# A change to a kernel

A Trainium2 kernel in Tile for eight cores. Each change is traced through the code before it is run; then its result is given, and at the end why.

## The inputs

From the reference program:

~~~python
kernel_name = 'mk_adaln_d1_jaxref_r4_1ace7e'
~~~

The reference program's inputs, by name, type and shape, before any split over the cores:

~~~text
L0_attn_hidden_states: bfloat16 [4, 512, 1024]
L0_attn_in_proj_w: bfloat16 [1024, 4096]
L0_attn_conv_w: bfloat16 [2048, 4]
L0_attn_conv_b: bfloat16 [2048]
L0_attn_x_proj_w: bfloat16 [96, 2048]
L0_attn_dt_proj_w: bfloat16 [2048, 64]
L0_attn_dt_bias: bfloat16 [2048]
L0_attn_A_log: bfloat16 [2048, 16]
L0_attn_D_param: bfloat16 [2048]
L0_attn_out_proj_w: bfloat16 [1024, 2048]
L0_attn_dt_ln_w: bfloat16 [64]
L0_attn_B_ln_w: bfloat16 [16]
L0_attn_C_ln_w: bfloat16 [16]
L0_ffn_W_res: bfloat16 [16, 1024]
L0_ffn_W_pre: bfloat16 [4, 1024]
L0_ffn_W_post: bfloat16 [4, 1024]
L0_ffn_H_res_base: bfloat16 [4, 4]
L0_ffn_H_pre_base: bfloat16 [4]
L0_ffn_H_post_base: bfloat16 [4]
L0_ffn_gate: bfloat16 [1]
L0_ffn_W_branch: bfloat16 [256, 256]
L0_c: bfloat16 [4, 1024]
L0_wmod: bfloat16 [1024, 6144]
~~~

## The kernel

This version passes the check below. Parts that the changes do not touch are left out, as marked.

~~~python
import concourse.bass as bass
import concourse.tile as tile
from concourse import mybir
from concourse.libnrt import PhysicalAddress, get_dma_mask_from_physical, logical_to_physical_core_id
from concourse.masks import make_identity
F32 = mybir.dt.float32
BF = mybir.dt.bfloat16
A = mybir.AluOpType
AF = mybir.ActivationFunctionType
AX = mybir.AxisListType
ET = mybir.EngineType
GROUPS = [list(range(8))]
P = 128
L = 512
NT = 4
H = 1024
KH = 8
ND = 8
N = 16
R = 64
ORDER = (1, 4, 5, 2, 6, 3, 7)
LEAD = 9
NDA = 5
PIECES = (6, 1, 1)
# ... lines 25 to 37 left out
def _phys(arm, logical):
    return logical_to_physical_core_id(logical, arm.node_id_4, trn_type="TRN2")
def kernel(tc, ins, outs):
    nc = tc.nc
    with tc.manual_schedule(engines={ET.PE, ET.Activation, ET.DVE, ET.Pool, ET.SP}):
        _body(tc, nc, ins, outs[0])
def _body(tc, nc, ins, out):
    x_d = ins["L0_attn_hidden_states"]
    def pool(name, **kw):
        return tc.sbuf_pool(name=name, bufs=1, **kw)
    with pool("const") as cp, tc.psum_pool(name="psum", bufs=1) as pp:
        xc = cp.tile([P, ND, L], BF, name="xc")
        sz = cp.tile([P, ND, L], BF, name="sz")
        woT = cp.tile([P, 16, H], BF, name="woT")
        yall = [cp.tile([P, 2, n, 256], BF, name=f"y{k}") for k, n in enumerate(PIECES)]
        ysall = [cp.tile([P, 2, n, 256], BF, name=f"ys{k}") for k, n in enumerate(PIECES)]
        where = {i: (k, i - sum(PIECES[:k])) for k, n in enumerate(PIECES) for i in range(sum(PIECES[:k]), sum(PIECES[: k + 1]))}
        modT = cp.tile([P, 8, 6], F32, name="modT")
        mods = cp.tile([P, 8, 6], F32, name="mods")
        AT = cp.tile([P, ND, N], F32, name="AT")
        w24T = cp.tile([P, KH, 24], BF, name="w24T")
        w24m = cp.tile([P, KH, 24], BF, name="w24m")
        wb = cp.tile([P, 2, 256], BF, name="wb")
        xtl = cp.tile([P, 2, H], BF, name="xtl")
        base = cp.tile([P, 24], F32, name="base")
        b24 = cp.tile([P, 24], F32, name="b24")
        gcol = cp.tile([P, 2], F32, name="gcol")
        Ddiag = cp.tile([P, ND, P], BF, name="Ddiag")
        gaD = cp.tile([P, KH, P], BF, name="gaD")
        hT = cp.tile([P, KH, L], BF, name="hT")
        wzB = cp.tile([P, KH, 768], BF, name="wzB")
        dpT = cp.tile([R, ND * P], BF, name="dpT")
        snT = cp.tile([R, L], BF, name="snT")
        bcT = cp.tile([16, L], BF, name="bcT")
        sn = cp.tile([P, NT, 96], BF, name="sn")
        cols = cp.tile([P, 24], F32, name="cols")
        cb1b = cp.tile([P, H], BF, name="cb1b")
        sbb = cp.tile([P, H], BF, name="sbb")
        gbb = cp.tile([P, H], BF, name="gbb")
        ident = cp.tile([P, P], BF, name="ident")
        mhalf = cp.tile([P, 8], F32, name="mhalf")
        def psmm(shape, dtype=F32):
            return pp.tile(shape, dtype, name="mm", tag="mm", bufs=3)
        def rsqrt(ap_, n):
            nc.gpsimd.tensor_tensor(out=ap_, in0=ap_, in1=mhalf[:, 0:n], op=A.pow)
        with pool("phase_a") as ap:
            x_sb = ap.tile([P, NT, H], BF, name="x_sb")
            c_sb = ap.tile([4, H], BF, name="c_sb")
            wmod = ap.tile([P, KH, 768], BF, name="wmod")
            wx = ap.tile([P, KH, 1024], BF, name="wx")
            wzA = ap.tile([P, KH, 256], BF, name="wzA")
            cw = ap.tile([P, ND, 4], BF, name="cw")
            rows = ap.tile([24, P], BF, name="rows")
            alog = ap.tile([P, ND, N], BF, name="alog")
            xpw = ap.tile([96, 1024], BF, name="xpw")
            dpw = ap.tile([P, ND, R], BF, name="dpw")
            lnw = ap.tile([P, 96], BF, name="lnw")
            w24 = ap.tile([24, H], BF, name="w24")
            bs = ap.tile([P, 25], BF, name="bs")
# ... lines 97 to 117 left out
            sc32 = ap.tile([P, KH, 4], F32, name="sc32")
            sc = ap.tile([P, KH, 2, 4], BF, name="sc")
            nc.scalar.activation(out=sc32[:], in_=cps[:], func=AF.Silu)
            xh = ap.tile([P, NT, H], BF, name="xh")
            agg = ap.tile([P, NT, 2], F32, name="agg")
            rst = ap.tile([P, NT], F32, name="rst")
            for t in range(NT - 1):
                st = ap.tile([P, 2, 6], F32, name="st", bufs=2)
# ... lines 126 to 131 left out
            asum = ap.tile([P, 3], F32, name="asum")
# ... lines 133 to 139 left out
            xpad = ap.tile([P, ND, L + 3], BF, name="xpad")
            nc.gpsimd.memset(xpad[:, :, 0:3], 0.0)
            nmr = ap.tile([P, NT], F32, name="nmr")
            nc.vector.tensor_mul(out=nmr[:], in0=agg[:, :, 0], in1=rst[:])
            nc.vector.tensor_scalar(out=nmr[:], in0=nmr[:], scalar1=-1.0, scalar2=None, op0=A.mult)
            def xhat(t):
                if t < 3:
                    nc.vector.tensor_scalar(out=xh[:, t, :], in0=x_sb[:, t, :], scalar1=agg[:, t, 0:1], scalar2=rst[:, t : t + 1], op0=A.subtract, op1=A.mult)
                else:
                    nc.scalar.activation(out=xh[:, t, :], in_=x_sb[:, t, :], func=AF.Identity, scale=rst[:, t : t + 1], bias=nmr[:, t : t + 1])
# ... lines 150 to 163 left out
            mlo = ap.tile([P, 6, 4], F32, name="mlo")
            mhi = ap.tile([P, 6, 4], F32, name="mhi")
# ... lines 166 to 176 left out
            gate_d = nc.dram_tensor("mods_copy", [P, 24], F32)
# ... lines 178 to 196 left out
            ca1 = cp.tile([P, 8], F32, name="ca1")
            cb1 = cp.tile([P, 8], F32, name="cb1")
            nc.vector.tensor_scalar(out=ca1[:], in0=mv[:, 8:16], scalar1=1.0, scalar2=None, op0=A.add)
            tps = []
            for kk in range(2):
                tp = pp.tile([P, 4, L], BF, name="db", tag="db", bufs=2)
# ... lines 203 to 217 left out
            warm_s = ap.tile([P, 1], F32, name="warm_s")
            nc.scalar.activation(out=warm_s[:], in_=mhalf[:, 0:1], func=AF.Silu)
            gg = cp.tile([P, 2, 8], F32, name="gg")
            gs = cp.tile([P, 2, 8], F32, name="gs")
            xpT = ap.tile([P, ND, 96], BF, name="xpT")
            sps = pp.tile([P, NT, 96], F32, name="yps", tag="yps", bufs=1)
            def xproj(i):
                for t in range(NT):
                    nc.tensor.matmul(sps[:, t, :], xc[:, i, t * P : (t + 1) * P], xpT[:, i, :], start=(i == 0 and t == 0), stop=(i == ND - 1 and t == NT - 1))
            def silu_x(i, src):
                nc.scalar.activation(out=xc[:, i, :], in_=src[:], func=AF.Silu, bias=cols[:, i : i + 1])
            def zproj_mm(i, ks=range(KH), ps=None):
                w, o = (wzA, i * P) if i < 2 else (wzB, (i - 2) * P)
                if ps is None:
                    ps = psmm([P, L])
                for k in ks:
                    nc.tensor.matmul(ps[:], w[:, k, o : o + P], hT[:, k, :], start=(k == 0), stop=(k == KH - 1))
                return ps
            def zproj(i):
                ps = zproj_mm(i)
                nc.scalar.activation(out=sz[:, i, :], in_=ps[:], func=AF.Silu)
            def pdb(shape, dtype):
                return pp.tile(shape, dtype, name="db", tag="db", bufs=2)
            def inproj(ps, i, ks):
                for k in ks:
                    nc.tensor.matmul(ps[:], wx[:, k, i * P : (i + 1) * P], hT[:, k, :], start=(k == 0), stop=(k == KH - 1))
# ... lines 244 to 249 left out
            cwf = ap.tile([P, ND, 4], F32, name="cwf")
            nc.vector.tensor_copy(out=cwf[:], in_=cw[:])
            rp = pp.tile([P, 24], BF, name="db", tag="db", bufs=2)
            nc.tensor.transpose(rp[:], rows[:], ident[0:24, 0:24])
            nc.vector.tensor_copy(out=cols[:], in_=rp[:])
            c7 = ap.tile([P, 2, 4, P], BF, name="c7")
# ... lines 256 to 273 left out
            for i in range(7):
                if i not in pss:
                    pss[i] = pdb([P, L], F32) if i == 3 else psmm([P, L])
                    inproj(pss[i], i, range(KH))
                ps = pss[i]
                nc.scalar.copy(out=xpad[:, i, 3:], in_=ps[:])
                if i < ND - 2:
                    acc = ap.tile([P, L], F32, name="acc", bufs=3)
# ... lines 282 to 291 left out
            HL = L // 2
            hv = (slice(0, HL), slice(HL, L))
            p7 = [psmm([P, HL]), pdb([P, HL], F32)]
            def in7(q):
                for k in range(KH):
                    nc.tensor.matmul(p7[q][:], wx[:, k, 7 * P : 8 * P], hT[:, k, hv[q]], start=(k == 0), stop=(k == KH - 1))
                nc.scalar.copy(out=xpad[:, 7, 3 + q * HL : 3 + (q + 1) * HL], in_=p7[q][:])
            def conv_pe(i, sl, ps):
                for k in range(4):
                    nc.tensor.matmul(ps[:], c7[:, i - 6, k, :], xpad[:, i, k + sl.start : k + sl.stop], start=(k == 0), stop=(k == 3))
            def silu_pe(i, sl, ps):
                nc.scalar.activation(out=xc[:, i, sl], in_=ps[:], func=AF.Silu, bias=cols[:, i : i + 1])
# ... lines 304 to 331 left out
            smine = [ap.tile([P, NT, c.stop - c.start], F32, name=f"smine{e}") for e, c in enumerate(parts)]
            sother = [ap.tile([P, NT, c.stop - c.start], F32, name=f"sother{e}") for e, c in enumerate(parts)]
# ... lines 334 to 352 left out
            warm = ap.tile([P, 1], F32, name="warm")
            nc.scalar.activation(out=warm[:], in_=mhalf[:, 0:1], func=AF.Softplus)
            z2 = pp.tile([P, L], F32, name="yps", tag="yps", bufs=1)
            ssm = ap.tile([P, NT, 96], F32, name="ssm")
            ssq = ap.tile([P, NT, 96], F32, name="ssq")
            ssw = ap.tile([P, NT, 64], F32, name="ssw")
            sswh = cp.tile([P, NT, 32], F32, name="sswh")
            rr = ap.tile([P, NT], F32, name="rr")
            rr2 = cp.tile([P, 2, NT], F32, name="rr2")
            lo, hi = slice(0, 64), slice(64, 96)
            def wrow(c):
                return lnw[:, c].unsqueeze(1).to_broadcast([P, NT, c.stop - c.start])
# ... lines 365 to 371 left out
            nc.vector.tensor_add(out=ssm[:, :, hi], in0=smine[1][:], in1=sother[1][:])
            nc.vector.tensor_mul(out=ssw[:, :, lo], in0=ssm[:, :, lo], in1=wrow(lo))
            nc.vector.tensor_mul(out=ssq[:, :, hi], in0=ssm[:, :, hi], in1=ssm[:, :, hi])
            nc.vector.tensor_mul(out=sswh[:], in0=ssm[:, :, hi], in1=wrow(hi))
            nc.vector.tensor_reduce(out=rr2[:].rearrange("p g t -> p t g"), in_=ssq[:, :, hi].rearrange("p t (g n) -> p t g n", n=16), axis=AX.X, op=A.add)
            nc.vector.tensor_tensor(out=sn[:, :, lo], in0=ssw[:, :, lo], in1=rr[:].unsqueeze(2).to_broadcast([P, NT, 64]), op=A.mult)
            nc.vector.tensor_scalar(out=rr2[:], in0=rr2[:], scalar1=1.0 / 16, scalar2=1e-6, op0=A.mult, op1=A.add)
            for g in range(2):
                rsqrt(rr2[:, g, :], 4)
            tp = psmm([P, L], BF)
            for t in range(NT):
                nc.tensor.transpose(tp[0:64, t * P : (t + 1) * P], sn[:, t, 0:64], ident[:])
            nc.vector.tensor_copy(out=dpT[:], in_=dpp[0:R, :])
            nc.vector.tensor_copy(out=snT[:], in_=tp[0:64, :])
            zproj_mm(1, range(6, 8), z1)
            def norm_bc(g):
                c = slice(64 + 16 * g, 80 + 16 * g)
                nc.vector.tensor_tensor(out=sn[:, :, c], in0=sswh[:, :, 16 * g : 16 * g + 16], in1=rr2[:, g, :].unsqueeze(2).to_broadcast([P, NT, 16]), op=A.mult)
            norm_bc(0)
        with pool("phase_s", reuse_waits="tile") as sp:
            dt = sp.tile([P, ND, L], F32, name="dt")
            uT = sp.tile([P, ND, NT, P], BF, name="uT")
            Bd = sp.tile([P, N, NT, P], BF, name="Bd")
            Cb = sp.tile([P, N, L], BF, name="Cb")
            dAs = [sp.tile([P, 2, L], F32, name=f"dA{q}") for q in range(NDA)]
            def dtproj_mm(i):
                ps = psmm([P, L])
                nc.tensor.matmul(ps[:], dpT[:, i * P : (i + 1) * P], snT[:], start=True, stop=True)
                return ps
            def dtproj(i, ps=None):
                if ps is None:
                    ps = dtproj_mm(i)
                nc.scalar.activation(out=dt[:, i, :], in_=ps[:], func=AF.Softplus, bias=cols[:, 8 + i : 9 + i])
            def make_u(i, eng):
                u = sp.tile([P, L], BF, name="u", bufs=1)
                eng.tensor_tensor(out=u[:], in0=dt[:, i, :], in1=xc[:, i, :], op=A.mult)
                return u
            def make_uT(i, u, copy):
                tp = psmm([P, NT, P], BF)
                for t in range(NT):
                    nc.tensor.transpose(tp[:, t, :], u[:, t * P : (t + 1) * P], ident[:])
                copy(out=uT[:, i], in_=tp[:])
            def make_Bd(n, eng):
                eng.tensor_tensor(
                    out=Bd[:, n], in0=ident[:].unsqueeze(1).to_broadcast([P, NT, P]),
                    in1=sn[:, :, 64 + n : 65 + n].to_broadcast([P, NT, P]), op=A.mult,
                )
            for q in range(NDA):
                nc.gpsimd.memset(dAs[q][:, :, 0:1], 0.0)
            dtproj(0)
            zproj_mm(2, range(3), z2)
            make_Bd(0, nc.vector)
            norm_bc(1)
            u0 = make_u(0, nc.vector)
            tp = psmm([P, L], BF)
            for t in range(NT):
                nc.tensor.transpose(tp[0:16, t * P : (t + 1) * P], sn[:, t, 80:96], ident[:])
            zproj_mm(2, range(3, 4), z2)
            nc.vector.tensor_copy(out=bcT[:], in_=tp[0:16, :])
            make_uT(0, u0, nc.vector.tensor_copy)
            zproj_mm(2, range(4, 7), z2)
            make_Bd(1, nc.vector)
            cdram = nc.dram_tensor("c_rows", [N, L], BF)
            bs2 = sp.tile([P, 24], BF, name="bs2")
            nc.sync.dma_start(out=cdram[:, :], in_=bcT[:])
            for q in range(4):
                nc.sync.dma_start(
                    out=Cb[:, q * 4 : (q + 1) * 4, :],
                    in_=cdram[q * 4 : (q + 1) * 4, :].partition_broadcast(P),
                )
            nc.sync.dma_start(out=wb[:], in_=ins["L0_ffn_W_branch"][:, :].rearrange("(k p) c -> p k c", p=P))
            nc.sync.dma_start(out=bs2[:, 0:16], in_=ins["L0_ffn_H_res_base"][:, :].flatten().partition_broadcast(P))
            nc.sync.dma_start(out=bs2[:, 16:20], in_=ins["L0_ffn_H_pre_base"][:].partition_broadcast(P))
            nc.sync.dma_start(out=bs2[:, 20:24], in_=ins["L0_ffn_H_post_base"][:].partition_broadcast(P))
            nc.sync.dma_start(out=xtl[:], in_=x_d[0, bass.ds(ht, 256), :].rearrange("(t p) h -> p t h", p=P))
            for n in range(2, 12):
                make_Bd(n, nc.gpsimd)
            wos = {}
            def load_wo(k):
                wo = sp.tile([P, 2048], BF, name="wo", bufs=2)
                wos[k] = wo
                nc.sync.dma_start(out=wo[:], in_=ins["L0_attn_out_proj_w"][k * P : (k + 1) * P, :])
            def wo_part(k, q):
                ps = psmm([P, 4, P])
                for e in range(4):
                    dti = q * 4 + e
                    nc.tensor.matmul(ps[:, e, :], wos[k][:, dti * P : (dti + 1) * P], gaD[:, k, :], start=True, stop=True)
                at(cnt + 2, lambda: nc.scalar.copy(out=woT[:, q * 4 : q * 4 + 4, k * P : (k + 1) * P], in_=ps[:]))
            def bcast_vec(col, dst, bias=0.0):
                for q in range(2):
                    ps = psmm([P, 512])
                    for e in range(4):
                        k = q * 4 + e
                        nc.tensor.matmul(ps[:, e * P : (e + 1) * P], col[:, k : k + 1].to_broadcast([P, P]), ident[:], start=True, stop=True)
                    at(cnt + 1 + q, lambda q=q, ps=ps: nc.scalar.copy(out=dst[:, q * 512 : (q + 1) * 512], in_=ps[:]))
            load_wo(0)
            load_wo(1)
            cbf = sp.tile([P, 3, 8], BF, name="cbf")
            held = {}
            def held_start(t, q):
                if (t, q) == (1, 1):
                    ps = pp.tile([P, 2, L], F32, name="db", tag="db", bufs=2)
                    held[t, q] = ps[:, 0, :]
                else:
                    ps = psmm([P, L])
                    held[t, q] = ps[:]
                nc.tensor.matmul(held[t, q], ident[:], xtl[:, t, q * 512 : (q + 1) * 512], start=True, stop=False)
            def held_mm(t, q, d, stop=False):
                h, i = divmod(d, ND)
                k, i = where[i]
                src = yall[k][:, h, i, t * P : (t + 1) * P]
                nc.tensor.matmul(held[t, q], src, woT[:, d, q * 512 : (q + 1) * 512], start=False, stop=stop)
            dA_chunks, dB_chunks, dC_chunks = ([d for d in range(16) if where[d % ND][0] == k] for k in range(3))
            todo = []
            for t, q in ((0, 0), (0, 1), (1, 0)):
                todo.append(lambda t=t, q=q: held_start(t, q))
                for d in dA_chunks:
                    todo.append(lambda t=t, q=q, d=d: held_mm(t, q, d))
            def exchange(src, dst):
                with tc.collective(replica_groups=GROUPS, shared_outs=[dst[:]], sems=1, alternate_barrier_sems=True) as cc:
                    (rs,) = cc.sems
                    for arm in tc.SwitchCoreId([ET.Pool], n=128):
                        me = arm.logical
                        hf = me % 2
                        tr = []
                        taken = 0
                        for m in (me, me ^ 1):
                            ph = _phys(arm, m)
                            free = get_dma_mask_from_physical(arm.pa.phys, ph) & ~taken
                            eng = [e for e in range(16) if free >> e & 1][:8]
                            assert len(eng) == 8
                            mask = sum(1 << e for e in eng)
                            taken |= mask
                            pa = PhysicalAddress.from_phys(ph)
                            tr.append(
                                bass.RemoteDMATransfer(
                                    dma_engine_mask=mask, srcs=[src[:, m % 2]],
                                    dsts=[bass.Dst(dst[:, hf], rid=pa.rid, pnc=pa.pnc, write_sem=rs.sem)],
                                    alu_op=bass.HOSTGEN_ALU_COPY,
                                )
                            )
                        cc.remote_dma_fused(tr)
                    cc.wait_inc(rs, 16, acquire=[dst[:]])
            ypss = {}
            pend = []
            acts = {}
            def at(c, fn):
                acts.setdefault(c, []).append(fn)
            def db_mm(db, i, n, q):
                for t in range(NT):
                    nc.tensor.matmul(db[:, q, t * P : (t + 1) * P], uT[:, i, t, :], Bd[:, n, t, :], start=True, stop=True)
            def finish_unit(unit):
                i, n2, g = unit
                if n2 == 0:
                    ypss[i] = pp.tile([P, L], F32, name="yps", tag="yps", bufs=1)
                    nc.tensor.matmul(ypss[i][:], Ddiag[:, i, :], xc[:, i, :], start=True, stop=False)
                for q in range(2):
                    nc.tensor.matmul(ypss[i][:], ident[:], g[:, q, :], start=False, stop=(n2 == N // 2 - 1 and q == 1))
                if n2 == N // 2 - 1:
                    k, e = where[i]
                    ys = ysall[k][:, :, e, :]
                    yt = ypss[i]
                    gate.append((i, ys, yt))
            def gate_y():
                i, ys, yt = gate.pop(0)
                nc.vector.tensor_tensor(
                    out=ys, in0=yt[:].rearrange("p (a b) -> p a b", a=2),
                    in1=sz[:, i, :].rearrange("p (a b) -> p a b", a=2), op=A.mult,
                )
                k, e = where[i]
                if e == PIECES[k] - 1:
                    exchange(ysall[k], yall[k])
            gate = []
            LAG = 4
            gated = False
            cnt = 0
            us = {}
            for i in range(ND):
                for n2 in range(N // 2):
                    dA = dAs[cnt % NDA]
                    if cnt == 5:
                        for c2 in range(5, 8):
                            for q2 in range(2):
                                n = c2 * 2 + q2
                                nc.scalar.activation(out=dAs[c2 % NDA][:, q2, 1:], in_=dt[:, i, 1:], func=AF.Exp, scale=AT[:, i, n : n + 1])
                    if cnt == 6:
                        us[1] = make_u(1, nc.vector)
                    db = pp.tile([P, 2, L], F32, name="db", tag="db", bufs=2)
                    for q in range(2):
                        n = n2 * 2 + q
                        if cnt == 0 and q:
                            nc.scalar.copy(out=sz[:, 1, :], in_=z1[:])
                        if cnt not in (5, 6, 7):
                            nc.scalar.activation(out=dA[:, q, 1:], in_=dt[:, i, 1:], func=AF.Exp, scale=AT[:, i, n : n + 1])
                        if cnt == 0 and q:
                            db1 = pp.tile([P, 2, L], F32, name="db", tag="db", bufs=2)
                        db_mm(db1 if cnt == 0 and q else db, i, n, q)
                    if gate:
                        gate_y()
                        gated = True
                    hs = sp.tile([P, 2, L], BF, name="hs", bufs=4)
                    for sl in ((slice(0, 1), slice(1, 2)) if cnt == 0 else (slice(0, 2),)):
                        if cnt == 0 and sl.start:
                            db = db1
                        nc.vector.tensor_tensor_scan(
                            out=hs[:, sl].rearrange("p a b -> p (a b)"), data0=dA[:, sl].rearrange("p a b -> p (a b)"),
                            data1=db[:, sl].rearrange("p a b -> p (a b)"), initial=0.0, op0=A.mult, op1=A.add,
                        )
                    g = sp.tile([P, 2, L], BF, name="g", bufs=4)
                    on_dve = cnt in (2, 63)
                    (nc.vector if on_dve else nc.gpsimd).tensor_tensor(out=g[:], in0=hs[:], in1=Cb[:, n2 * 2 : n2 * 2 + 2, :], op=A.mult)
                    pend.append((i, n2, g))
                    if cnt in (5, 6):
                        for j in ((1, 2, 3, 4, 5), (6, 7))[cnt - 5]:
                            dtproj(j, pre.get(j))
                    if gated:
                        gated = False
                    elif cnt != 5:
                        while len(pend) > (LAG if cnt < 58 else 3):
                            finish_unit(pend.pop(0))
                    if cnt == 0:
                        zproj_mm(2, range(7, 8), z2)
                    if cnt in (0, 1):
                        for n in range(12 + 2 * cnt, 14 + 2 * cnt):
                            make_Bd(n, nc.gpsimd)
                    if cnt == 2:
                        nc.scalar.copy(out=sz[:, 2, :], in_=z2[:])
                    if cnt == 4:
                        pre = {j: dtproj_mm(j) for j in (1, 2, 3)}
                    if cnt == 6:
                        make_uT(1, us[1], nc.vector.tensor_copy)
                    if 7 <= cnt < 17:
                        j = (cnt - 7) // 2 + 3
                        if cnt % 2:
                            zt = zproj_mm(j, range(4))
                        else:
                            zproj_mm(j, range(4, 8), zt)
                            at(cnt + 2, lambda j=j, zt=zt: nc.scalar.copy(out=sz[:, j, :], in_=zt[:]))
                    if cnt == 19:
                        nc.scalar.activation(out=sz[:, 1:8, :], in_=sz[:, 1:8, :], func=AF.Silu)
                    if n2 == 0 and 0 < i < ND - 1:
                        us[i + 1] = make_u(i + 1, nc.gpsimd)
                    if n2 == 4 and 0 < i < ND - 1:
                        make_uT(i + 1, us[i + 1], lambda out, in_: at(cnt + 3, lambda: nc.scalar.copy(out=out, in_=in_)))
                    for fn in acts.pop(cnt, ()):
                        fn()
                    if 20 <= cnt < 52:
                        k, q = divmod(cnt - 20, 4)
                        wo_part(k, q)
                        if q == 3 and k + 2 < KH:
                            load_wo(k + 2)
                    if i == 1 and n2 == 1:
                        nc.gpsimd.tensor_copy(out=base[:], in_=bs2[:])
                        nc.vector.tensor_copy(out=cbf[:, 0, :], in_=cb1[:])
                        nc.vector.tensor_copy(out=cbf[:, 1, :], in_=mv[:, 24:32])
                        nc.vector.tensor_copy(out=cbf[:, 2, :], in_=gg[:, 1, :])
                        nc.vector.tensor_scalar(out=gcol[:, 0:1], in0=gcol[:, 0:1], scalar1=1.0, scalar2=None, op0=A.add)
                        nc.vector.reciprocal(out=gcol[:, 0:1], in_=gcol[:, 0:1])
                        nc.vector.tensor_scalar(out=gcol[:, 1:2], in0=gcol[:, 0:1], scalar1=-1.0, scalar2=1.0, op0=A.mult, op1=A.add)
                    if 50 <= cnt < 53:
                        bcast_vec(cbf[:, cnt - 50], (cb1b, sbb, gbb)[cnt - 50])
                    if cnt == 53:
                        lp = psmm([P, 24])
                        for k in range(KH):
                            nc.tensor.matmul(lp[:], cbf[:, 1, k : k + 1].to_broadcast([P, P]), w24T[:, k, :], start=(k == 0), stop=(k == KH - 1))
                        at(cnt + 2, lambda: nc.scalar.copy(out=b24[:], in_=lp[:]))
                    if cnt >= 54:
                        for _ in range(4 if cnt < 60 else 2):
                            if todo:
                                todo.pop(0)()
                    cnt += 1
            while pend:
                for _ in range(3):
                    if todo:
                        todo.pop(0)()
                finish_unit(pend.pop(0))
            gate_y()
            while todo:
                todo.pop(0)()
            for t, q in ((0, 0), (0, 1)):
                for d in dB_chunks:
                    held_mm(t, q, d)
            held_start(1, 1)
            for d in dA_chunks[:2]:
                held_mm(1, 1, d)
            for t, q in ((0, 0), (0, 1), (1, 0), (1, 1)):
                if t and q:
                    for d in dA_chunks[2:-1]:
                        held_mm(1, 1, d)
                    late = dA_chunks[-1:] + dB_chunks + dC_chunks
                    break
                for d in (dB_chunks if t else []) + dC_chunks:
                    held_mm(t, q, d, stop=(d == dC_chunks[-1]))
        with pool("phase_t", reuse_waits="tile") as tp_:
            _tail(tc, nc, out, tp_, pp, held, locals())
def _tail(tc, nc, out, tp_, pp, held, env):
    ident, mhalf, cb1b, sbb, gbb = (env[k] for k in ("ident", "mhalf", "cb1b", "sbb", "gbb"))
    w24m, b24, base, gcol, wb = (env[k] for k in ("w24m", "b24", "base", "gcol", "wb"))
    rsqrt = env["rsqrt"]
    xh = tp_.tile([P, 2, H], BF, name="xh")
    xhT = tp_.tile([P, 2, KH, P], BF, name="xhT")
    h2 = tp_.tile([P, 2, H], BF, name="h2")
    lgs = tp_.tile([P, 2, 24], F32, name="lgs")
    scr = tp_.tile([P, H], BF, name="scr")
    ms = tp_.tile([P, 2], F32, name="ms")
    ms2 = tp_.tile([P, 2, 2], F32, name="ms2")
    rst = tp_.tile([P, 2], F32, name="rst")
    nmr = tp_.tile([P, 2], F32, name="nmr")
    agg = tp_.tile([P, 2, 2], F32, name="agg")
    st = tp_.tile([P, 2, 2, 6], F32, name="st")
    recv = tp_.tile([P, 8, 2, H], BF, name="recv")
    ob = tp_.tile([P, 2, H], BF, name="ob")
    x2s = tp_.tile([P, 2, H], F32, name="x2s")
    x2h = tp_.tile([P, 2, H], BF, name="x2h")
    x2l = tp_.tile([P, 2, H], BF, name="x2l")
    ttr = pp.tile([P, 2, KH, P], BF, name="db", tag="db", bufs=2)
    lps = pp.tile([P, 2, 24], F32, name="yps", tag="yps", bufs=1)
    def stats(t, q):
        nc.vector.bn_stats(out=st[:, t, q, :], in_=held[t, q])
    def aggr(t):
        nc.vector.bn_aggr(out=agg[:, t, :], in_=st[:, t])
    def rstd(t):
        nc.vector.tensor_scalar(out=rst[:, t : t + 1], in0=agg[:, t, 1:2], scalar1=1e-5, scalar2=None, op0=A.add)
        rsqrt(rst[:, t : t + 1], 1)
    def norm(t):
        nc.vector.scalar_tensor_tensor(out=nmr[:, t : t + 1], in0=agg[:, t, 0:1], scalar=-1.0, in1=rst[:, t : t + 1], op0=A.mult, op1=A.mult)
        nc.scalar.activation(out=xh[:, t, 0:512], in_=held[t, 0], func=AF.Identity, scale=rst[:, t : t + 1], bias=nmr[:, t : t + 1])
        nc.vector.tensor_scalar(out=xh[:, t, 512:], in0=held[t, 1], scalar1=agg[:, t, 0:1], scalar2=rst[:, t : t + 1], op0=A.subtract, op1=A.mult)
        for k in (4, 5, 6, 7, 0, 1, 2, 3):
            nc.tensor.transpose(ttr[:, t, k, :], xh[:, t, k * P : (k + 1) * P], ident[:])
    def h2_half(t, q, eng):
        c = slice(q * 512, (q + 1) * 512)
        eng.tensor_tensor(out=h2[:, t, c], in0=xh[:, t, c], in1=cb1b[:, c], op=A.mult)
        eng.tensor_tensor(out=h2[:, t, c], in0=h2[:, t, c], in1=sbb[:, c], op=A.add)
    def square(t, q):
        c = slice(q * 512, (q + 1) * 512)
        nc.scalar.activation(out=scr[:, c], in_=h2[:, t, c], func=AF.Square, scale=1.0 / 32, accum_out=ms2[:, t, q : q + 1])
    def lg_mm(t, ks):
        for k in ks:
            nc.tensor.matmul(lps[:, t, :], xhT[:, t, k, :], w24m[:, k, :], start=(k == 4), stop=(k == 3))
    def lgs_add(t):
        nc.vector.tensor_add(out=lgs[:, t, :], in0=lps[:, t, :], in1=b24[:])
    def ms_var(t):
        nc.vector.tensor_scalar(out=ms[:, t : t + 1], in0=ms2[:, t, 0:1], scalar1=ms2[:, t, 1:2], scalar2=1.1920929e-07, op0=A.add, op1=A.add)
        rsqrt(ms[:, t : t + 1], 1)
    def logits(t):
        nc.vector.scalar_tensor_tensor(out=lgs[:, t, :], in0=lgs[:, t, :], scalar=ms[:, t : t + 1], in1=base[:], op0=A.mult, op1=A.add)
    cI = tp_.tile([P, 4, 4], F32, name="cI")
    nc.gpsimd.memset(cI[:], 0.0)
    for i in range(4):
        nc.gpsimd.tensor_copy(out=cI[:, i, i : i + 1], in_=gcol[:, 1:2])
    stats(0, 0)
    stats(0, 1)
    aggr(0)
    rstd(0)
    stats(1, 0)
    norm(0)
    for d in env["late"]:
        env["held_mm"](1, 1, d, stop=(d == env["late"][-1]))
    h2_half(0, 1, nc.vector)
    square(0, 1)
    h2_half(0, 0, nc.vector)
    for c in (slice(4, 8), slice(0, 4)):
        nc.vector.tensor_copy(out=xhT[:, 0, c], in_=ttr[:, 0, c])
    lg_mm(0, (4, 5, 6, 7, 0, 1, 2, 3))
    square(0, 0)
    ms_var(0)
    lgs_add(0)
    stats(1, 1)
    logits(0)
    Z = [tp_.tile([P, 4, 4], F32, name=f"Z{t}") for t in range(2)]
    Z2 = [tp_.tile([P, 4, 4], F32, name=f"Y{t}") for t in range(2)]
    E_ = [tp_.tile([P, 4, 4], F32, name=f"E{t}") for t in range(2)]
    s1 = [tp_.tile([P, 4], F32, name=f"s1{t}") for t in range(2)]
    s2 = [tp_.tile([P, 4], F32, name=f"s2{t}") for t in range(2)]
    s3 = [tp_.tile([P, 4], F32, name=f"s3{t}") for t in range(2)]
    coef = [tp_.tile([P, 16], F32, name=f"coef{t}") for t in range(2)]
    def rb(s):
        return s[:].unsqueeze(2).to_broadcast([P, 4, 4])
    def cbr(s):
        return s[:].unsqueeze(1).to_broadcast([P, 4, 4])
    def colv(z):
        return z[:].rearrange("p i j -> p j i")
    def chain(t):
        lres = lgs[:, t, 0:16].rearrange("p (i j) -> p i j", j=4)
        V = nc.vector
        z, z2, e = Z[t], Z2[t], E_[t]
        yield lambda: V.tensor_reduce(out=s1[t][:], in_=lres, axis=AX.X, op=A.max)
        yield lambda: V.tensor_sub(out=z[:], in0=lres, in1=rb(s1[t]))
        yield lambda: (nc.scalar.activation(out=e[:], in_=z[:], func=AF.Exp, scale=10.0),
                       V.tensor_reduce(out=s2[t][:], in_=colv(z), axis=AX.X, op=A.max))
        yield lambda: V.tensor_sub(out=z[:], in0=z[:], in1=cbr(s2[t]))
        yield lambda: (nc.scalar.activation(out=z2[:], in_=z[:], func=AF.Exp, scale=10.0),
                       V.tensor_reduce(out=s3[t][:], in_=e[:], axis=AX.X, op=A.add))
        yield lambda: V.reciprocal(out=s3[t][:], in_=s3[t][:])
        yield lambda: V.tensor_mul(out=z2[:], in0=z2[:], in1=rb(s3[t]))
        for it in range(50):
            if it:
                yield lambda: V.tensor_reduce(out=s1[t][:], in_=z[:], axis=AX.X, op=A.add)
                yield lambda: V.reciprocal(out=s1[t][:], in_=s1[t][:])
                yield lambda: V.tensor_mul(out=z2[:], in0=z[:], in1=rb(s1[t]))
            yield lambda: V.tensor_reduce(out=s2[t][:], in_=colv(z2), axis=AX.X, op=A.add)
            yield lambda: V.reciprocal(out=s2[t][:], in_=s2[t][:])
            yield lambda it=it: (V.tensor_mul(out=z[:], in0=z2[:], in1=cbr(s2[t])), warm(z, t) if it == (45, 47)[t] else None)
        yield lambda: V.scalar_tensor_tensor(
            out=coef[t][:].rearrange("p (i j) -> p i j", j=4), in0=z[:], scalar=gcol[:, 0:1], in1=cI[:], op0=A.mult, op1=A.add
        )
    sm = tp_.tile([P, 4, 4], F32, name="sm")
    smr = tp_.tile([P, 4], F32, name="smr")
    smr2 = tp_.tile([P, 4], F32, name="smr2")
    dpre = tp_.tile([P, 2, 4, P], BF, name="dpre")
    dpost = tp_.tile([P, 2, 4, P], BF, name="dpost")
    xpT = tp_.tile([P, 2, 2, P], BF, name="xpT")
    yb = tp_.tile([P, 2, 256], BF, name="yb")
    ybg = tp_.tile([P, 2, 4, 256], BF, name="ybg")
    h2g = tp_.tile([P, 2, H], BF, name="h2g")
    fin = {}
    def softmax():
        V = nc.vector
        yield lambda: V.tensor_copy(out=sm[:].rearrange("p (t g) n -> p t g n", g=2), in_=lgs[:, :, 16:24].rearrange("p t (g n) -> p t g n", n=4))
        yield lambda: V.tensor_reduce(out=smr[:], in_=sm[:], axis=AX.X, op=A.max)
        yield lambda: (V.tensor_sub(out=sm[:], in0=sm[:], in1=smr[:].unsqueeze(2).to_broadcast([P, 4, 4])),
                       nc.scalar.activation(out=sm[:], in_=sm[:], func=AF.Exp))
        yield lambda: None
        yield lambda: None
        yield lambda: V.tensor_reduce(out=smr2[:], in_=sm[:], axis=AX.X, op=A.add)
        yield lambda: V.reciprocal(out=smr2[:], in_=smr2[:])
        yield lambda: (V.tensor_mul(out=sm[:], in0=sm[:], in1=smr2[:].unsqueeze(2).to_broadcast([P, 4, 4])), mid())
    def mid():
# ... lines 801 to 810 left out
        xps = pp.tile([P, 2, 2, P], F32, name="yps", tag="yps", bufs=1)
# ... lines 812 to 816 left out
        yps = pp.tile([P, 2, 256], F32, name="yps", tag="yps", bufs=1)
# ... lines 818 to 829 left out
        for t in range(2):
            for q in range(2):
                tag, bufs = ("db", 2) if t else ("mm", 3)
                fin[t, q] = pp.tile([P, L], F32, name=tag, tag=tag, bufs=bufs)[:]
                nc.tensor.matmul(fin[t, q], ident[:], x2h[:, t, q * 512 : (q + 1) * 512], start=True, stop=False)
# ... lines 835 to 838 left out
    dg = [tp_.tile([P, 16, P], BF, name=f"dg{t}") for t in range(2)]
    def diag(t, i, kind, lo=0, hi=4):
        lo, hi = i * 4 + lo, i * 4 + hi
        if kind == "act":
            for e in range(lo, hi):
                nc.scalar.activation(out=dg[t][:, e, :], in_=ident[:], func=AF.Copy, scale=coef[t][:, e : e + 1])
        elif kind == "dve":
            for e in range(lo, hi):
                nc.vector.tensor_scalar(out=dg[t][:, e, :], in0=ident[:], scalar1=coef[t][:, e : e + 1], scalar2=None, op0=A.mult)
# ... lines 848 to 852 left out
    def mix(t, order):
        for i in order:
            for j in range(4):
                nc.tensor.matmul(
                    fin[t, i // 2][:, (i % 2) * 256 : (i % 2 + 1) * 256], dg[t][:, i * 4 + j, :],
                    h2g[:, t, j * 256 : (j + 1) * 256], start=False, stop=(i % 2 == 1 and j == 3),
                )
    wt = tp_.tile([P, 16], BF, name="wt")
    ACT0 = (0, 4, 5, 8, 9)
    dve0 = []
    def warm(z, t):
        nc.scalar.copy(out=wt[:], in_=z[:].rearrange("p i j -> p (i j)"))
        ps = pp.tile([P, L], F32, name="mm", tag="mm", bufs=3)
        for _ in range((14, 5)[t]):
            nc.tensor.matmul(ps[0:16, :], wt[:], h2g[:, 0, 0:512], start=True, stop=True)
    def finish0():
        for q in range(2):
            mix(0, (2 * q, 2 * q + 1))
            nc.scalar.copy(out=ob[:, 0, q * 512 : (q + 1) * 512], in_=fin[0, q])
# ... lines 872 to 875 left out
    def run0():
        nonlocal pos
        if pos < len(c0):
            c0[pos]()
            pos += 1
            if pos == len(c0):
                for e in ACT0:
                    nc.scalar.activation(out=dg[0][:, e, :], in_=ident[:], func=AF.Copy, scale=coef[0][:, e : e + 1])
                diag(0, 2, "pool", 2, 4)
                diag(0, 3, "pool")
                dve0.extend(e for e in range(10) if e not in ACT0)
    run0()
    aggr(1)
# ... lines 889 to 909 left out
    for k, op in enumerate(c1):
        run0()
        op()
        if dve0:
            e = dve0.pop(0)
            nc.vector.tensor_scalar(out=dg[0][:, e, :], in0=ident[:], scalar1=coef[0][:, e : e + 1], scalar2=None, op0=A.mult)
            if not dve0:
                finish0()
        if k >= 4 and sf:
            sf.pop(0)()
    while dve0:
        e = dve0.pop(0)
        nc.vector.tensor_scalar(out=dg[0][:, e, :], in0=ident[:], scalar1=coef[0][:, e : e + 1], scalar2=None, op0=A.mult)
        if not dve0:
            finish0()
    for q in range(2):
# ... lines 926 to 934 left out
    for arm in tc.SwitchCoreId([ET.Pool, ET.SP, ET.Activation], n=256):
# ... lines 936 to 947 left out
        else:
            cc.wait_entry_barrier(synchronizes=[recv[:]])
            near = sorted(range(1, 8), key=lambda s: ORDER.index(s))
            for t in range(2):
# ... lines 952 to 954 left out
                for s in near:
# ... lines 956 to 962 left out
                    cc.wait_inc(sems[t * 7 + s - 1], 2 * n, acquire=[recv[:, s, t]])
                    eng = nc.sync if s not in (5, 3, 7) else nc.scalar if t else nc.gpsimd
                    eng.dma_start(out=ov[:, s, t], in_=recv[:, s, t])
    out_cc.__exit__(None, None, None)
~~~

## The check

Each version is built for the chip and then run in the instruction-level simulator with its race detector on. The run must end, and the outputs must be finite and agree with the reference within bounds. A version can fail by a data race, a semaphore race, a deadlock, NaN or inf, wrong values, a read of memory that it has not written, or a refusal by the build. The simulator fills memory that was never written with NaN and refuses most reads of bytes that still belong to an earlier tile. Tile gives a tile its slot at its first write; tiles of one tag take their slots in the order in which the code first writes them, while other ready work may be reordered; a deadlock over slots is found when the kernel is built.

## Change 1, to the kernel above

~~~diff
--- before.py
+++ after.py
@@ -569,7 +569,7 @@
                     if gate:
                         gate_y()
                         gated = True
-                    hs = sp.tile([P, 2, L], BF, name="hs", bufs=4)
+                    hs = sp.tile([P, 2, L], BF, name="hs", bufs=6)
                     for sl in ((slice(0, 1), slice(1, 2)) if cnt == 0 else (slice(0, 2),)):
                         if cnt == 0 and sl.start:
                             db = db1
~~~

### Trace

1. The diff has one hunk. `hs = sp.tile([P, 2, L], BF, name="hs", bufs=4)` gets `bufs=6`. It touches tag "hs" of pool `phase_s` in SBUF. The shape, dtype, engines, indices, PSUM tags and semaphores are unaltered.

2. Does the ring itself stay sound? A slot is 2·512·2 = 2048 bytes per partition. One `hs` is taken per trip, 64 in all. The writer is `nc.vector.tensor_tensor_scan(` and the reader is `in0=hs[:], in1=Cb[...]`, on DVE at cnt 2 and 63 and on Pool otherwise. Trip 6 is now the first to reuse a slot, after the product that read it, where trip 4 was before. Tile orders that reuse by the release of the tile. At cnt 0 the two scans write halves 0 and 1, so all of `hs` is written before the product reads it. Ordering is only loosened, and no race comes from it.

3. Could a deadlock over slots arise? More slots remove waits for a free `hs` and add none. `g` still has `bufs=4`, and `finish_unit` still pops when `len(pend)` exceeds LAG = 4, as printed. Its slots and those of "db" are not touched. This closes on the direction of the change: fewer waits.

4. Is there room? Growth is 2·2048 = 4096 bytes per partition. `phase_s` opens after `phase_a` has closed, inside `const`, so the two live pools to be added are `const` and `phase_s`. First `const`, in bytes per partition:
 - `xc` 8192, `sz` 8192, `woT` 16·1024·2 = 32768: 49152.
 - `yall` 1024·(6+1+1) = 8192, `ysall` 8192: 65536.
 - `modT` 192, `mods` 192, `AT` 512, `w24T` 384, `w24m` 384: 67200.
 - `wb` 1024, `xtl` 4096, `base` 96, `b24` 96, `gcol` 8: 72520.
 - `Ddiag` 2048, `gaD` 2048, `hT` 8192, `wzB` 12288: 97096.
 - `dpT` 2048, `snT` 1024, `bcT` 1024, `sn` 768, `cols` 96: 102056.
 - `cb1b`, `sbb`, `gbb` 6144, `ident` 256, `mhalf` 32: 108488.
 - `ca1`, `cb1` 64, `gg`, `gs` 128, `sswh` 512, `rr2` 32: 109224.
 Tiles with fewer partitions, such as `dpT` with 64, still take their bytes on every partition. Further `const` tiles may lie in left-out lines; they could only add.

5. Now `phase_s` before the change:
 - `dt` 8·512·4 = 16384, `uT` 8192, `Bd` 16384, `Cb` 16384: 57344.
 - `dAs` 5·4096 = 20480: 77824.
 - `u` 1024, `bs2` 48, `wo` 2·4096 = 8192, `cbf` 48: 87136.
 - `hs` 4·2048 = 8192, `g` 8192: 103520.
 Sum with `const`: 109224 + 103520 = 212744.

6. What is the limit? The Trainium skill's SBUF page gives 224 KiB active per partition on trn2, less 16 KiB for the DMA descriptor scratch, about 208 KiB: roughly 229376 − 16384 = 212992 bytes. The version before the change fits with 248 bytes left, which agrees with its passing. Rounding small tiles up to 32 bytes adds 24 for `gcol` and 16 each for `bs2` and `cbf`, giving 212800, still inside.

7. After the change the printed tiles need 212744 + 4096 = 216840 bytes, which is 3848 above 212992. Can another pool's bytes be borrowed? `woT`, `sz`, `xc` and `yall` are tiles of `const` with `bufs=1`, and `const` stays open through `phase_t`. Within `phase_s` each tag holds its own slots, and `reuse_waits="tile"` concerns waits on earlier bytes, not the size of the pool. `phase_a` bytes are already free at this point, so nothing further is released. Even one extra buffer, 2048 bytes, would exceed the 248 left.

8. Other pools: `phase_t` opens after `phase_s` has closed and is not altered. PSUM is not altered.

9. Weighing: ring order and deadlock close in steps 2 and 3. The space sum does not close: 216840 against about 208 KiB is met when the pool is laid out, before any instruction runs, on every schedule. The one doubt is whether the builder really withholds the whole 16 KiB scratch; without that, 216840 would fit in 229376. The 248-byte margin before the change fits a kernel sized to the smaller limit. The forecast is a refusal by the build for lack of SBUF space.

Verdict before the run: the build refuses it (chance of passing: 10 in 100).

### Result

The version was refused by the build.

~~~text
ValueError: Not enough space for pool "phase_s" with 105.125 kb per partition, max_allocated=0 in MemoryType.SB. There was 101.15625 kb per partition left
Pool allocated at kernel.py:444
~~~

## Trying a fix

Step 7 already found this fault. The message says that `phase_s` asks for 105.125 kb, which is 107648 bytes: the 103520 of step 5, 32 of rounding and the 4096 added by `bufs=6`. Only 101.15625 kb, or 103584 bytes, was left, so a repair must free at least 4064 bytes.

~~~diff
--- before.py
+++ after.py
@@ -21,5 +21,5 @@
 ORDER = (1, 4, 5, 2, 6, 3, 7)
 LEAD = 9
-NDA = 5
+NDA = 4
 PIECES = (6, 1, 1)
 def input_shard_spec():
~~~

Dropping one `dAs` tile frees 4096 bytes: 103552 fit in 103584, with 32 left. `hs` keeps six slots. At cnt 5 the early exponentials fill tiles 1, 2 and 3, whose scans 1 to 3 precede them in the code; tile 0 belongs to trip 4. Each kept tile has column 0 cleared. Later exponentials wait for the scan four trips back, so no slot cycle appears. The main risk is a fault that the refusal hid. Chance of passing: 90 in 100.

The patched version passed the check.

The run confirms that the patched version fits and passes the check; it was not run on a chip. It does not test the margin of 32 bytes by itself, nor other ways to free the space. The patch cures the fault and keeps all six `hs` slots. It gives up one `dAs` tile, so the exponentials can run four trips ahead of the scans and not five. No order beyond that reuse is added.

## Why change 1 failed

A pool must fit in the bytes per partition that the enclosing open pools leave, whatever the order of the instructions. The rule comes from the build's message, and the code supplies the sum. Before the change only 32 bytes protected `phase_s`, while one more `hs` slot takes 2048, so even `bufs=5` would not have fitted without space freed elsewhere.

On a chip. The build refuses this version, so no program exists and nothing reaches a chip.

The trace in hindsight. Steps 4 to 7 decided it: the count of pool bytes against the space left. Their margin was wrong. Step 6 has "248 bytes left", step 7 repeats "the 248 left" and step 9 its "248-byte margin"; the true margin was 103584 − 103552 = 32. Step 6's padded "212800" misses no byte of the tiles: it leaves 192 under 212992, 160 more than the true margin, so the usable limit is a little below 212992. Step 7's "3848 above" should be 4064.

Step 9's doubt over the 16 KiB scratch is settled in effect, since a limit of 224 KiB would have left room. Step 4 rested on left-out lines for further `const` tiles. The ring and deadlock checks of steps 2 and 3 were not reached in the refused build. The patched version, which keeps the six slots, passes in agreement with them.

To carry over. When a change raises `bufs` of a tile in a pool already near full, add up that pool and every enclosing open pool in bytes, padding each tile to 32, and compare the sum with the usable bytes per partition before looking at any ordering.
